# A change to a kernel

A Trainium2 kernel in raw Bass. Each change is traced through the code before it is run; then its result is given, and at the end why.

## The inputs

From the reference program:

~~~python
kernel_name = 'mk_vit_tower_postln_d2_tok_img768_r4_5e2490'
~~~

The reference program's inputs, by name, type and shape:

~~~text
x: float32 [16, 3, 96, 96]
L0_tok_conv_w: float32 [192, 3, 16, 16]
L0_tok_conv_b: float32 [192]
L0_tok_pos_table: float32 [1024, 192]
L0_attn_w_qkv: float32 [192, 576]
L0_attn_b_qkv: float32 [576]
L0_attn_w_proj: float32 [192, 192]
L0_attn_b_proj: float32 [192]
L0_ffn_ln1_g: float32 [192]
L0_ffn_ln1_b: float32 [192]
L0_ffn_in_w: float32 [576, 192]
L0_ffn_in_b: float32 [576]
L0_ffn_out_w: float32 [192, 192]
L0_ffn_out_b: float32 [192]
L0_ffn_mlp_w1: float32 [192, 768]
L0_ffn_mlp_b1: float32 [768]
L0_ffn_mlp_w2: float32 [768, 192]
L0_ffn_mlp_b2: float32 [192]
L0_ffn_ln2_g: float32 [192]
L0_ffn_ln2_b: float32 [192]
L0_ffn_gate_w: float32 [4, 192]
L0_ffn_gate_b: float32 [4]
L0_ffn_exp_w1: float32 [4, 192, 768]
L0_ffn_exp_b1: float32 [4, 768]
L0_ffn_exp_w2: float32 [4, 768, 192]
L0_ffn_exp_b2: float32 [4, 192]
L1_attn_Wq: float32 [192, 192]
L1_attn_bq: float32 [192]
L1_attn_Wk: float32 [192, 192]
L1_attn_bk: float32 [192]
L1_attn_Wv: float32 [192, 192]
L1_attn_bv: float32 [192]
L1_ffn_gumbel_weights: float32 [3]
L1_ffn_n1l_g: float32 [192]
L1_ffn_n1l_b: float32 [192]
L1_ffn_n1s_g: float32 [192]
L1_ffn_n1s_b: float32 [192]
L1_ffn_w_qkv: float32 [192, 576]
L1_ffn_w_proj: float32 [192, 192]
L1_ffn_b_proj: float32 [192]
L1_ffn_n2l_g: float32 [192]
L1_ffn_n2l_b: float32 [192]
L1_ffn_n2s_g: float32 [192]
L1_ffn_n2s_b: float32 [192]
L1_ffn_w_fc1: float32 [192, 768]
L1_ffn_b_fc1: float32 [768]
L1_ffn_w_fc2: float32 [768, 192]
L1_ffn_b_fc2: float32 [192]
~~~

## The kernel

This version passes the check below. Parts that the changes do not touch are left out, as marked.

~~~python
import numpy as np
import concourse.bass as bass
from concourse import mybir
from contextlib import ExitStack
F32 = mybir.dt.float32
F32R = mybir.dt.float32r
ALU = mybir.AluOpType
ACT = mybir.ActivationFunctionType
AX = mybir.AxisListType
IMAGES, IN_CH, SIDE_PX, PATCH = 16, 3, 96, 16
GRID = SIDE_PX // PATCH
SEQ = GRID * GRID
TOKENS = IMAGES * SEQ
DIM, HEADS, HIDDEN, EXPERTS = 192, 12, 768, 4
HEAD = DIM // HEADS
PATCH_K = IN_CH * PATCH * PATCH // 128
HALF = DIM // 2
TILE = 96
TILES = TOKENS // TILE
BLOCK = TOKENS // 2
BTILES = TILES // 2
HK = HIDDEN // 128
PAIRS = IMAGES // 2
BPAIRS = PAIRS // 2
PAIR = 2 * SEQ
SECOND = 64
ROWS = SECOND + SEQ
GROUP = 3
GROUPS = HEADS // GROUP
GK = GROUP * SEQ
GV = GROUP * HEAD
GW = GV + GROUP
HHEADS = HEADS // 2
POOL_FROM = 5
EPS = 1e-5
WARM = 5
BANK = 512
SLOT = 256
KEEP = (DIM, DIM // 2, DIM // 3)
COLS = ["A0_bq", "A0_bk", "A0_bv", "ln1_g", "ln1_b", "A1_bq", "A1_bk", "A1_bv", "ln2_g", "ln2_b",
        "A2_bq", "A2_bk", "n1l_g", "n1l_b", "n1s_g", "n1s_b", "n2l_g", "n2l_b", "n2s_g", "n2s_b"]
HCOLS = ["M", "E0", "E1", "E2", "E3", "F"]
BROWS = ["conv_b", "A0_bp", "A1_bp", "mlp_b2", "A2_bv", "A3_bp", "fc2_b"]
GATE_AT = len(BROWS) * DIM
GUM_AT = GATE_AT + EXPERTS
NROWS = GUM_AT + 3
ID_AT = 0
HM_AT = ID_AT + 128
VM_AT = HM_AT + HHEADS
AM_AT = VM_AT + GROUPS * GW
GT_AT = AM_AT + PAIR
GE_AT = GT_AT + EXPERTS * EXPERTS
NCONST = GE_AT + EXPERTS * EXPERTS
MHA = {0: 0, 1: 1, 3: 2}
ROUNDS = ["M", "E0", "E1", "E2", "E3", "F"]
X_OF = {0: 0, 1: 1, 2: 4, 3: 5}
NORM_OF = {0: "a", 2: "c", 3: "n2"}
NORM_BEHIND = {("M", 0): "ln2", ("M", 1): "ln2", ("E3", 0): "b", ("E3", 1): "b", ("F", 0): "d", ("V2", 1): "d"}
def _front(a, b):
    return [("x", X_OF[a], b), ("k", a, b), ("q", a, b), ("vt", a, b)]
def _attend(a, b, before, norm, split, then):
    s, e, t, w = [[(n, a, b, i) for i in range(BPAIRS)] for n in "SETW"]
    v = [("v", a, b, j) for j in range(2)]
    out = [] if not before else [("z2", before[1])] if before[0] == 2 else [("O", *before)]
    o = [s[0]] + out + [e[0], s[1], e[1]] + ([("p", *before)] if before else [])
    if then[-1][0] == "h" and then[0] == ("x", 2, 0):
        return o + [t[0], then[0], s[2], v[0], e[2], t[1], s[3], v[1], e[3], w[0], then[2], t[2], w[1]] + split + [
            t[3], w[2], w[3], then[3]]
    o += [t[0], s[2], v[0], e[2]] + norm + [t[1], s[3]]
    if then[-1][0] == "h":
        return o + [v[1], e[3], w[0], then[0], t[2], w[1]] + split + [t[3], w[2], ("table", "gelu"), w[3], then[2], then[3]]
    return o + [w[0], then[0], e[3], t[2], w[1]] + _residual_norm(norm) + [then[1]] + split + [
        v[1], t[3], then[2], w[2], then[3], w[3]]
def _residual_norm(norm):
    return [("nh",) + n[1:] for n in norm if n[1] in ("a", "c")]
def _hidden(rnd, b):
    return [("h", rnd, b, i) for i in range(HK // 2)]
def _order():
    o = [("c", 0), ("c", 1), ("x", 0, 0), ("x", 0, 1), ("k", 0, 0), ("q", 0, 0), ("vt", 0, 0)]
    o += _attend(0, 0, (), [], [("ws", 0, 0)], [("nop",)] + _front(0, 1)[1:])
    o += _attend(0, 1, (0, 0), [("n", "a", 0)], [("ws", 0, 1)], _front(1, 0))
    o += _attend(1, 0, (0, 1), [("n", "a", 1)], [("ws", 1, 0)], _front(1, 1))
    h = _hidden("M", 0)
    o += _attend(1, 1, (1, 0), [], [("ws", 1, 1)], [("x", 2, 0), ("nop",)] + h[0:2])
    o += [("O", 1, 1), h[2], ("p", 1, 1), ("x", 2, 1), ("s", "M", 0)]
    h = _hidden("M", 1)
    o += [("n", "ln2", 0), h[0], h[1], ("x", 3, 0), h[2], ("gate", 0), ("ws", 2, 0)]
    h = _hidden("E0", 0)
    o += [h[0], ("s", "M", 1), ("n", "ln2", 1), h[1], h[2], ("x", 3, 1), ("s", "E0", 0), ("gate", 1), ("comb",), ("ws", 2, 1)]
    o += _hidden("E0", 1) + [("ws", 3, 0)]
    for e in range(1, EXPERTS):
        if e > 1:
            o += [("s", f"E{e - 1}", 0)]
        o += _hidden(f"E{e}", 0) + [("s", f"E{e - 1}", 1)]
        if e + 2 < len(ROUNDS):
            o += [("ws", e + 2, 1)]
        h = _hidden(f"E{e}", 1)
        if e == 3:
            o += [("s", "E3", 0), ("n", "b", 0)] + h[0:2] + [("x", 4, 0), h[2]]
        elif e == 1:
            o += [("ct",), h[0], ("cb", 0), h[1], ("cb", 1), h[2], ("branches",)]
        else:
            o += h
        if e + 3 < len(ROUNDS):
            o += [("ws", e + 3, 0)]
    o += [("k", 2, 0), ("q", 2, 0), ("table", "exp"), ("s2", 0), ("e2", 0), ("s", "E3", 1), ("t2", 0), ("z2", 0),
          ("n", "b", 1), ("x", 4, 1), ("p", 2, 0), ("k", 2, 1), ("q", 2, 1), ("n", "c", 0), ("s2", 1), ("x", 5, 0), ("e2", 1), ("nh", "c", 0)]
    o += _front(3, 0)[1:] + [("t2", 1)]
    o += _attend(3, 0, (2, 1), [("n", "c", 1)], [], _front(3, 1))
    h = _hidden("F", 0)
    o += _attend(3, 1, (3, 0), [("n", "n2", 0)], [], [("x", 6, 0), ("nop",)] + h[0:2])
    o += [("O", 3, 1), h[2], ("p", 3, 1), ("n", "n2", 1), ("s", "F", 0), ("x", 6, 1), ("n", "d", 0)]
    o += _hidden("F", 1) + _hidden("V1", 1) + [("s", "F", 1)] + _hidden("V2", 1) + [("s", "V1", 1), ("s", "V2", 1)]
    o += [("n", "d", 1)]
    with_statistics = []
    for p in o:
        with_statistics.append(p)
        if p[0] == "p" and p[1] in NORM_OF:
            with_statistics.append(("st", NORM_OF[p[1]], p[2]))
        elif p[1:] in NORM_BEHIND and p[0] == "s":
            with_statistics.append(("st", NORM_BEHIND[p[1:]], p[2]))
    return with_statistics
ORDER = _order()
SPLIT_X = [(2, 0), (2, 1), (3, 0), (3, 1), (6, 0), (6, 1)]
def _vector_order():
    o = list(ORDER)
    def move(piece, behind):
        o.remove(piece)
        o.insert(o.index(behind) + 1, piece)
    move(("h", "M", 0, 2), ("p", 1, 1))
    move(("h", "F", 0, 2), ("p", 3, 1))
    move(("st", "d", 0), ("x", 6, 1))
    move(("s", "E0", 0), ("comb",))
    move(("h", "M", 0, 0), ("W", 1, 1, 3))
    move(("h", "E3", 1, 1), ("x", 4, 0))
    for a in MHA:
        for b in range(2):
            move(("S", a, b, 3), ("W", a, b, 0))
    return o
def _scalar_order():
    o = list(ORDER)
    h = ("h", "M", 0, 0)
    o.remove(h)
    o.insert(o.index(("T", 1, 1, 3)) + 1, h)
    o.insert(o.index(("T", 1, 1, 2)) + 1, ("table", "gelu"))
    return o
VECTOR_ORDER = _vector_order()
SCALAR_ORDER = _scalar_order()
IDLE = {
    ("x", 2, 1): 3, ("x", 3, 0): 2, ("x", 3, 1): 2, ("s", "E0", 0): 8, ("h", "E1", 0, 0): 3, ("k", 2, 0): 2, ("s2", 0): 4,
    ("z2", 0): 2, ("x", 4, 1): 2, ("s2", 1): 4, ("k", 3, 0): 5, ("z2", 1): 3, ("T", 1, 1, 3): 2, ("T", 3, 1, 3): 8,
    ("h", "F", 0, 1): 2, ("s", "F", 0): 6, ("x", 6, 1): 2, ("h", "F", 1, 0): 9, ("s", "V1", 1): 3, ("s", "V2", 1): 4,
    ("h", "V2", 1, 0): 2, ("h", "V2", 1, 1): 2, ("h", "V2", 1, 2): 2, ("h", "V1", 1, 0): 2, ("h", "V1", 1, 1): 2,
    ("h", "V1", 1, 2): 2,
}
def _emptying(piece):
    kind = piece[0]
    if kind == "x":
        return 0 if piece[1:] in SPLIT_X else 2 if piece[1] in GAINS else 1
    if kind in ("k", "q", "vt", "h"):
        return 2
    if kind == "O":
        return 2
    if kind == "v":
        return GROUP
    return 1 if kind in ("c", "p", "gate", "ct", "cb", "s2", "t2", "z2") else None
GAINS = {1: (("ln1_g", "ln1_b"),) * 2, 3: (("ln2_g", "ln2_b"),) * 2,
         5: (("n1l_g", "n1l_b"), ("n1s_g", "n1s_b")), 6: (("n2l_g", "n2l_b"), ("n2s_g", "n2s_b"))}
TURNS = [p for p in ORDER if _emptying(p) is not None]
TURN = {p: i for i, p in enumerate(TURNS)}
EMPTIED = {}
# ... lines 172 to 175 left out
def _numbered(kind):
    return {p: i for i, p in enumerate([p for p in ORDER if p[0] == kind])}
HIDDEN_NO, SECOND_NO, SPLIT_NO, VALUES_NO = _numbered("h"), _numbered("s"), _numbered("ws"), _numbered("v")
NORMS = {"a": 2, "ln2": 1, "b": 1, "c": 2, "n2": 1, "d": 1}
LAST_NORM = ("d", 1)
NORM_NO, NORMED_FIRST, NORMED = {}, {}, {}
_at = 0
for _p in [p for p in ORDER if p[0] in ("n", "nh")]:
    _at += BTILES
    NORMED[_p[1:]] = _at
# ... lines 186 to 188 left out
WIDTH = {"V1": KEEP[1], "V2": KEEP[2]}
RESIDUAL_AT = {("c", 0): ("A0", 0), ("c", 1): ("A0", 1)}
for _b in range(2):
    RESIDUAL_AT[("nh", "a", _b)] = ("A1", _b)
    RESIDUAL_AT[("p", 1, _b)] = ("M", _b)
    RESIDUAL_AT[("n", "ln2", _b)] = ("E", _b)
    RESIDUAL_AT[("n", "b", _b)] = ("A2", _b)
    RESIDUAL_AT[("nh", "c", _b)] = ("A3", _b)
    RESIDUAL_AT[("n", "n2", _b)] = ("F", _b)
RESIDUAL_NO = {RESIDUAL_AT[p]: i for i, p in enumerate([p for p in ORDER if p in RESIDUAL_AT])}
def tower(nc, x, conv_w, pos, qkv0, proj0, inw, outw, mw1, mw2, ew1, ew2, eb2, gw, qkv2, qkv3, proj3,
          fw1, fw2, cols, hcols, brows, const, out):
    ctx = ExitStack()
    with ctx:
        def sb(name, shape, dt=F32):
            return ctx.enter_context(nc.sbuf_tensor(name, shape, dt))
        def sem(name):
            return ctx.enter_context(nc.semaphore(name))
# ... lines 207 to 226 left out
        idle = sb("idle", [128, 1])
# ... lines 228 to 230 left out
        KB = keys[0:HALF, :].rearrange("p (a i h m) -> p a i h m", a=2, i=IMAGES, h=HHEADS)
        H = sb("H", [TILE, TILES, DIM])
        RB = sb("RB", [TILE, TILES, DIM])
        Y = sb("Y", [TILE, TILES, DIM])
        NRM = sb("NRM", [TILE, TILES, DIM])
        XT = sb("XT", [HALF, 2, TOKENS])
        XS = [sb(f"XT_{part}", [HALF, 2, TOKENS], F32R) for part in ("hi", "lo")]
        VT3 = sb("VT3", [HALF, 2, IMAGES // 2, GROUP * SEQ])
        QT = sb("QT", [HALF, 2, TOKENS])
        KT = sb("KT", [HALF, 2, TOKENS])
        OT = KT
# ... lines 242 to 244 left out
        V = values[0:GK, :].rearrange("p (i g w) -> p i g w", i=IMAGES, g=GROUPS)
        conv_sb = values[:, 0:PATCH_K * DIM].rearrange("p (k c) -> p k c", k=PATCH_K)
        pos_sb = values[0:TILE, PATCH_K * DIM:(PATCH_K + TILES) * DIM].rearrange("p (t c) -> p t c", t=TILES)
        XP = values[0:PAIR, 0:PAIRS * DIM].rearrange("p (t c) -> p t c", t=PAIRS)
        P = sb("P", [ROWS, 2, HEADS, SEQ])
        PT = sb("PT", [GK, 2, GROUPS, ROWS])
        O = sb("O", [ROWS, BPAIRS, DIM])
# ... lines 252 to 262 left out
        L = sb("L", [TILE, TILES, EXPERTS])
        LX = sb("LX", [TILE, TILES, EXPERTS])
        LE = sb("LE", [TILE, TILES, EXPERTS])
# ... lines 266 to 268 left out
        comb = sb("comb", [TILE, TILES, EXPERTS])
        combT = QT[0:EXPERTS, 0, :]
        G = [ctx.enter_context(nc.psum_tensor(f"G{i}", [128, 2, BANK], F32)) for i in range(2)]
        R = ctx.enter_context(nc.psum_tensor("R", [128, 4, BANK], F32))
        R_slots = R[:, :, :].rearrange("p b n -> p (b n)")
        h_dram = nc.dram_tensor("h_scratch", [TOKENS, DIM], F32).ap()
        def gslots(turn, parts, n):
            g = G[TURN[turn] % 2][0:parts, :, :].rearrange("p b n -> p (b n)")
            return g.rearrange("p (s c) -> p s c", c=SLOT)[:, 0:n, 0:DIM]
        def gbanks(turn, parts, n):
            return G[TURN[turn] % 2][0:parts, :, 0:n]
        def bt(b):
            return slice(b * BTILES, (b + 1) * BTILES)
        def bc(b):
            return slice(b * BLOCK, (b + 1) * BLOCK)
        def col(name, half):
            return cols_sb[:, COLS.index(name), half:half + 1]
        def row(name, parts, n):
            i = BROWS.index(name)
            return brows_sb[0:parts, i * DIM:(i + 1) * DIM].unsqueeze(1).broadcast_to([parts, n, DIM])
        LOADS = [f"x{t}" for t in range(BTILES + 1)] + ["conv_w", "pos", "brows", "const", "cols", "qkv0", "qkv1", "qkv2", "qkv3", "proj0",
# ... lines 290 to 312 left out
        hid_hi, hid_lo = sem("hid_hi"), sem("hid_lo")
# ... lines 314 to 328 left out
        def wait_full(eng, turn):
            eng.wait_ge(full, TURN[turn] + 1)
        def wait_emptied(eng, turn):
            if turn[0] == "x" and turn[1:] in SPLIT_X:
                n = 2 * (SPLIT_X.index(turn[1:]) + 1)
                eng.wait_ge(xs_hi, n)
                eng.wait_ge(xs_sum, n)
                return
            eng.wait_ge(emptied[TURN[turn] % 2], EMPTIED[turn])
        def pair_no(a, b, t):
            return (2 * MHA[a] + b) * BPAIRS + t
        def wait_hid_free(eng, rnd, b):
            n = HIDDEN_NO["h", rnd, b, 0]
            before = [h for h in list(HIDDEN_NO)[:n] if HID_AT[h[1], h[2]] == HID_AT[rnd, b]]
            if before:
                eng.wait_ge(rfull, BTILES * (SECOND_NO["s", before[-1][1], before[-1][2]] + 1))
        def wait_slot_free(eng, r, i):
            if r >= 2 and i == 0:
                wait_full(eng, ("h", ROUNDS[r - 2], 1, HK // 2 - 1))
            elif r >= 2:
                eng.wait_ge(rfull, BTILES * (SECOND_NO["s", ROUNDS[r - 2], 1] + 1))
# ... lines 350 to 352 left out
            def load(name, dst, src):
                sp.dma_start(dst, src).then_inc(loaded[name], 16)
            def load_raw(i, src):
                if i >= 2:
                    sp.wait_ge(ws_hi, i - 1)
                    sp.wait_ge(ws_lo, i - 1)
                sp.dma_start(raw[i % 2][:], src).then_inc(raw_loaded[i % 2], 16)
# ... lines 360 to 396 left out
        def _(pe):
            mm, tr = nc.tensor.matmul, nc.tensor.transpose
            def idle(piece, bank):
                for i in range(IDLE.get(piece, 0)):
                    mm(bank[:, 0:128], ident, ident, start=True, stop=True)
            def claim(turn):
                if TURN[turn] >= 2:
                    wait_emptied(pe, TURNS[TURN[turn] - 2])
                idle(turn, G[TURN[turn] % 2][:, 0, :])
            def mm_split(o, w, m, start, stop):
                mm(o, w[0], m[0], start=start, stop=False)
                mm(o, w[0], m[1], start=False, stop=False)
                return mm(o, w[1], m[0], start=False, stop=stop)
            def patches(b):
                if b == 0:
                    pe.wait_ge(loaded["conv_w"], 16)
                g = gslots(("c", b), TILE, BTILES)
                for t in range(BTILES):
                    if b == 0 or t == 0:
                        pe.wait_ge(loaded[f"x{b * BTILES + t}"], 16)
                    for k in range(PATCH_K):
                        last = mm(g[:, t, :], xp_sb[:, b, t, k, :], conv_sb[:, k, :],
                                  start=(k == 0), stop=(k == PATCH_K - 1))
                last.then_inc(full, 1)
# ... lines 421 to 438 left out
            def project(n, a, b):
                claim((n, a, b))
                if n == "k":
                    pe.wait_ge(loaded[f"qkv{a}"], 16)
                    wait_emptied(pe, ("x", X_OF[a], b))
                g = gbanks((n, a, b), HALF, BLOCK)
                at = {"q": 0, "k": DIM, "vt": 2 * DIM}[n]
                for i in range(2):
                    for k in range(2):
                        last = mm(g[:, i, :], qkv_sb[a][:, k, at + i * HALF:at + (i + 1) * HALF], XT[:, k, bc(b)],
                                  start=(k == 0), stop=(k == 1))
                last.then_inc(full, 1)
            def project_out(a, b):
# ... lines 452 to 458 left out
                claim(turn)
                wait_emptied(pe, ("z2", b) if a == 2 else ("O", a, b))
                g = gslots(turn, TILE, BTILES)
                for t in range(BTILES):
# ... lines 463 to 466 left out
            def values_of(a, b, j):
                turn = ("v", a, b, j)
                claim(turn)
                wait_emptied(pe, ("vt", a, b))
                g = gslots(turn, GK, 4)
                for i in range(4):
                    for k in range(2):
                        last = tr(g[:, i, k * HALF:(k + 1) * HALF], VT3[:, k, 4 * j + i, :], ident[0:HALF, 0:HALF])
                last.then_inc(full, 1)
            def scores(a, b, t):
# ... lines 477 to 485 left out
                for s in range(2):
                    i = 2 * (b * BPAIRS + t) + s
                    for k in range(2):
                        last = mm(R[SECOND * s:SECOND * s + SEQ, n % 2, k * HHEADS * SEQ:(k + 1) * HHEADS * SEQ],
                                  QT[:, k, i * SEQ:(i + 1) * SEQ],
                                  KB[:, k, i, :, :].rearrange("p h m -> p (h m)"), start=True, stop=True)
                last.then_inc(scored, 1)
            def transpose_probs(a, b, t):
                n = pair_no(a, b, t)
                if n >= 1:
                    pe.wait_ge(pt_ready, n)
                idle(("T", a, b, t), R[:, 2, :])
                if a == 0:
                    pe.wait_ge(shifted, n + 1)
# ... lines 500 to 506 left out
            def mix(a, b, t):
# ... lines 508 to 516 left out
                for s in range(2):
                    for g in range(GROUPS):
                        last = mm(R[SECOND * s:SECOND * s + SEQ, 3, g * GW:(g + 1) * GW],
                                  PT[:, n % 2, g, SECOND * s:SECOND * s + SEQ],
                                  V[:, 2 * (b * BPAIRS + t) + s, g, :], start=True, stop=True)
                last.then_inc(mixed, 1)
            def transpose_out(a, b):
                turn = ("O", a, b)
                claim(turn)
                pe.wait_ge(o_ready, pair_no(a, b, BPAIRS))
                g = gbanks(turn, HALF, BPAIRS * 2 * SECOND)
                for t in range(BPAIRS):
                    for k in range(2):
                        last = tr(g[:, k, 2 * SECOND * t:2 * SECOND * t + ROWS], O[:, t, k * HALF:(k + 1) * HALF], ident[0:ROWS, 0:ROWS])
                last.then_inc(full, 1)
            def hidden(rnd, b, i):
                r = ROUNDS.index("F" if rnd in WIDTH else rnd)
                turn = ("h", rnd, b, i)
                claim(turn)
                if i == 0:
                    pe.wait_ge(ws_hi, 2 * r + 1)
                    pe.wait_ge(ws_lo, 2 * r + 1)
                    n = SPLIT_X.index(({"M": 2, "F": 6, "V1": 6, "V2": 6}.get(rnd, 3), b)) + 1
                    pe.wait_ge(xs_hi, 2 * n)
                    pe.wait_ge(xs_lo, n)
                g = gbanks(turn, 128, BLOCK)
                w = w_parts[r % 2][0]
                keep = WIDTH.get(rnd, HALF)
                for u in range(2):
                    at = (2 * i + u) * 128
                    for k in range(1 if rnd in WIDTH else 2):
                        last = mm_split(g[:, u, :], [p[0:keep, k, at:at + 128] for p in w],
                                        [p[0:keep, k, bc(b)] for p in XS], k == 0, k == 1 or rnd in WIDTH)
                last.then_inc(full, 1)
            def second(rnd, b):
                r = ROUNDS.index("F" if rnd in WIDTH else rnd)
                no = SECOND_NO["s", rnd, b]
                before = [s for s in list(SECOND_NO)[:no] if s[2] == b]
                if before:
                    pe.wait_ge(rfree, BTILES * (SECOND_NO[before[-1]] + 1))
                idle(("s", rnd, b), R[:, 2 * b, :])
                pe.wait_ge(ws_hi, 2 * r + 2)
                pe.wait_ge(ws_lo, 2 * r + 2)
                h = HIDDEN_NO["h", rnd, b, HK // 2 - 1] + 1
                pe.wait_ge(hid_hi, h)
                pe.wait_ge(hid_lo, h)
                width = WIDTH.get(rnd, DIM)
                src = hid[HID_AT[rnd, b]]
                for t in range(BTILES):
                    at = 2 * BANK * b + SLOT * t
                    for k in range(HK):
                        if rnd in WIDTH:
                            both = R_slots[0:TILE, at:at + 2 * width].rearrange("p (u c) -> p u c", u=2)
                            hi, lo = [p[:, k, t * TILE:(t + 1) * TILE] for p in src]
                            mm(both, hi, w_both[r % 2][1][:, k, :, 0:width], start=(k == 0), stop=False)
                            last = mm(R_slots[0:TILE, at:at + width], lo, w_parts[r % 2][1][0][:, k, 0:width],
                                      start=False, stop=(k == HK - 1))
                            continue
                        last = mm_split(R_slots[0:TILE, at:at + width], [p[:, k, t * TILE:(t + 1) * TILE] for p in src],
                                        [p[:, k, 0:width] for p in w_parts[r % 2][1]], k == 0, k == HK - 1)
                    last.then_inc(rfull, 1)
            def gate(b):
                pe.wait_ge(loaded["gw"], 16)
                wait_emptied(pe, ("x", 3, b))
                claim(("gate", b))
                for t in range(BTILES):
                    at = b * BLOCK + t * TILE
                    for k in range(2):
                        last = mm(gbanks(("gate", b), TILE, BTILES * EXPERTS)[:, 0, t * EXPERTS:(t + 1) * EXPERTS],
                                  XT[:, k, at:at + TILE], gw_sb[:, k, :], start=(k == 0), stop=(k == 1))
                last.then_inc(full, 1)
            def transpose_comb():
                pe.wait_ge(comb_ready, 1)
                claim(("ct",))
                g = gbanks(("ct",), EXPERTS, BLOCK)
                for t in range(TILES):
                    at = (t % BTILES) * TILE
                    last = tr(g[:, t // BTILES, at:at + TILE], comb[:, t, :], ident[0:TILE, 0:TILE])
                last.then_inc(full, 1)
            def expert_biases(b):
                if b == 0:
                    pe.wait_ge(loaded["eb2"], 16)
                    wait_emptied(pe, ("ct",))
                claim(("cb", b))
                for t in range(BTILES):
                    at = b * BLOCK + t * TILE
                    last = mm(gslots(("cb", b), TILE, BTILES)[:, t, :], combT[:, at:at + TILE], eb2_sb[:],
                              start=True, stop=True)
                last.then_inc(full, 1)
            def single_scores(b):
                claim(("s2", b))
                wait_emptied(pe, ("k", 2, b))
                wait_emptied(pe, ("q", 2, b))
                g = gbanks(("s2", b), PAIR, BLOCK)
                for t in range(BPAIRS):
                    at = b * BLOCK + t * PAIR
                    for k in range(2):
                        last = mm(g[:, 0, t * PAIR:(t + 1) * PAIR], QT[:, k, at:at + PAIR], KT[:, k, at:at + PAIR],
                                  start=(k == 0), stop=(k == 1))
                last.then_inc(full, 1)
            def single_transpose(b):
                pe.wait_ge(single, 2 * b + 2)
                claim(("t2", b))
                g = gbanks(("t2", b), PAIR, BLOCK)
                for t in range(BPAIRS):
                    last = tr(g[:, 0, t * PAIR:(t + 1) * PAIR], P1[b][:, t, :], ident[0:PAIR, 0:PAIR])
                last.then_inc(full, 1)
            def single_mix(b):
                claim(("z2", b))
                wait_emptied(pe, ("t2", b))
                pe.wait_ge(xp_loaded[b], 16)
                g = gbanks(("z2", b), HALF, BLOCK)
                for t in range(BPAIRS):
                    for k in range(2):
                        last = mm(g[:, k, t * PAIR:(t + 1) * PAIR], XP[:, b * BPAIRS + t, k * HALF:(k + 1) * HALF],
                                  P1T[:, b * BPAIRS + t, :], start=True, stop=True)
                last.then_inc(full, 1)
            pe.wait_ge(warm_set, 1)
            for i in range(WARM):
                mm(R[0:HALF, 2, 0:BLOCK], QT[:, 0, 0:HALF], QT[:, 0, 0:BLOCK], start=True, stop=True)
            for kind, *at in ORDER:
                if kind == "c":
# ... lines 639 to 650 left out
                    mix(*at)
                elif kind == "O":
                    transpose_out(*at)
                elif kind == "p":
                    project_out(*at)
                elif kind == "h":
                    hidden(*at)
                elif kind == "s":
                    second(*at)
                elif kind == "gate":
                    gate(*at)
                elif kind == "ct":
                    transpose_comb()
                elif kind == "cb":
                    expert_biases(*at)
                elif kind == "s2":
                    single_scores(*at)
                elif kind == "t2":
                    single_transpose(*at)
                elif kind == "z2":
                    single_mix(*at)
        @block.scalar
        def _(act):
            A = nc.scalar.activation
            def out_of(turn, ins):
                ins.then_inc(emptied[TURN[turn] % 2], 1)
            def channels(k, b):
# ... lines 678 to 681 left out
                g = gbanks(turn, HALF, BLOCK)
                split = (k, b) in SPLIT_X
                dst = (XS[0] if split else XT)[:, :, bc(b)]
                if not split and k not in GAINS:
                    out_of(turn, A(dst, g, ACT.Copy))
                    return
                for a in range(2):
# ... lines 689 to 691 left out
                    else:
                        ins = [(ACT.Copy, {})]
                    if split and a == 1:
                        act.wait_ge(xs_sum, 2 * SPLIT_X.index((k, b)) + 1)
                    ins = A(dst[:, a, :], g[:, a, :], ins[0][0], **ins[0][1])
                    if split:
                        ins.then_inc(xs_hi, 1)
                    else:
                        out_of(turn, ins)
            def value_channels(a, b):
                turn = ("vt", a, b)
                n = VALUES_NO["v", a, b, 0]
                if n:
                    wait_full(act, list(VALUES_NO)[n - 1])
                wait_full(act, turn)
                for k in range(2):
                    out_of(turn, A(VT3[:, k, :, :].rearrange("p i (r m) -> p i r m", r=GROUP),
                                   gbanks(turn, HALF, BLOCK)[:, k, :].rearrange("p (i m) -> p i m", m=SEQ)
                                   .unsqueeze(2).broadcast_to([HALF, IMAGES // 2, GROUP, SEQ]), ACT.Copy))
            def keys_or_queries(n, a, b):
                turn = (n, a, b)
                wait_full(act, turn)
                g = gbanks(turn, HALF, BLOCK)
                for i in range(2):
                    dst = (KT if n == "k" else QT)[:, i, bc(b)]
                    if a == 3:
                        out_of(turn, A(dst, g[:, i, :], ACT.Copy))
                    else:
                        out_of(turn, A(dst, g[:, i, :], ACT.Identity, bias=col(f"A{a}_b{n}", i)))
            def weights(a, b, t):
                n = pair_no(a, b, t)
                p = P[:, n % 2, :, :].rearrange("p h m -> p (h m)")
                scale = HEAD ** -0.5
                if a == 0:
                    act.wait_ge(scored, n + 1)
                    if n >= 2:
                        act.wait_ge(turned, n - 1)
                    A(p, R[0:ROWS, n % 2, 0:HEADS * SEQ], ACT.Square, bias=1.0, scale=scale).then_inc(shifted, 1)
                else:
                    act.wait_ge(shifted, n + 1)
                    A(p, p, ACT.Exp, scale=scale).then_inc(probs, 1)
            def copy_transposed(a, b, t):
                n = pair_no(a, b, t)
                act.wait_ge(turned, n + 1)
                if n >= 2:
                    act.wait_ge(mixed, n - 1)
                dst, src = PT[:, n % 2, :, :].rearrange("p g r -> p (g r)"), R[0:GK, 2, 0:GROUPS * ROWS]
                (A(dst, src, ACT.Identity, bias=1.0) if a == 0 else A(dst, src, ACT.Copy)).then_inc(pt_ready, 1)
            def values_of(a, b, j):
                turn = ("v", a, b, j)
                wait_full(act, turn)
                src = gslots(turn, GK, 4).rearrange("p i (g c) -> p i g c", g=GROUPS)
                at = b * IMAGES // 2 + 4 * j
                for h in range(GROUP):
                    ch = slice(h * HEAD, (h + 1) * HEAD)
                    out_of(turn, A(V[:, at:at + 4, :, ch], src[:, :, :, ch], ACT.Identity, bias=0.0,
                                   scale=vmask[:, 0, h * HEAD:h * HEAD + 1]))
            def attention_out(a, b):
                turn = ("O", a, b)
                wait_full(act, turn)
                for k in range(2):
                    src = gbanks(turn, HALF, BPAIRS * 2 * SECOND)[:, k, :].rearrange("p (i r) -> p i r", r=SECOND)[:, :, 0:SEQ]
                    dst = OT[:, k, bc(b)].rearrange("p (i m) -> p i m", m=SEQ)
                    out_of(turn, A(dst, src, ACT.Copy) if a == 3 else
                           A(dst, src, ACT.Identity, bias=col(f"A{a}_bv", k)))
            def gelu(rnd, b, i):
# ... lines 758 to 760 left out
                if n == 0:
                    act.wait_ge(loaded["hcols"], 16)
                if n >= 2:
                    act.wait_ge(hid_lo, n - 1)
                wait_full(act, turn)
                bias = HCOLS.index("F" if rnd in WIDTH else rnd)
                for u in range(2):
                    out_of(turn, A(tmp[:, u, :], gbanks(turn, 128, BLOCK)[:, u, :], ACT.Gelu,
                                   bias=hcols_sb[:, bias, 2 * i + u:2 * i + u + 1]))
                if rnd in WIDTH:
                    return
                wait_emptied(act, turn)
                if i == 0:
                    wait_hid_free(act, rnd, b)
                dst = hid[HID_AT[rnd, b]][0][:, 2 * i:2 * i + 2, :]
                if (rnd, b) in BRANCH:
                    j = BRANCH[rnd, b]
                    A(dst, tmp, ACT.Identity, bias=0.0, scale=gum[:, j:j + 1]).then_inc(hid_hi, 1)
                else:
# ... lines 780 to 786 left out
            act.wait_ge(loaded["const"], 16)
            A(idle[:], const_sb[:, 0:1], ACT.Exp)
            act.wait_ge(loaded["brows"], 16)
            for kind, *at in SCALAR_ORDER:
# ... lines 791 to 798 left out
                elif kind == "E":
                    weights(*at)
                elif kind == "table":
                    A(idle[:], const_sb[:, 0:1], {"exp": ACT.Exp, "gelu": ACT.Gelu}[at[0]])
                elif kind == "T":
                    copy_transposed(*at)
                elif kind == "O":
                    attention_out(*at)
                elif kind == "h":
                    gelu(*at)
                elif kind == "comb":
                    act.wait_ge(logit_diff, 1)
                    A(LE[:], LX[:], ACT.Tanh).then_inc(logit_tanh, 1)
                elif kind == "ct":
                    wait_full(act, ("ct",))
                    out_of(("ct",), A(combT.rearrange("p (b t) -> p b t", b=2), gbanks(("ct",), EXPERTS, BLOCK), ACT.Copy))
                elif kind == "e2":
                    b = at[0]
                    p = P1[b]
                    act.wait_ge(single, 2 * b + 1)
                    A(p, p, ACT.Exp, scale=DIM ** -0.5).then_inc(single_exp, 1)
                elif kind == "t2":
                    turn, b = ("t2", at[0]), at[0]
                    wait_full(act, turn)
                    out_of(turn, A(P1T[:, b * BPAIRS:(b + 1) * BPAIRS, :].rearrange("p t m -> p (t m)"),
                                   gbanks(turn, PAIR, BLOCK)[:, 0, :], ACT.Copy))
                elif kind == "z2":
                    turn = ("z2", at[0])
                    wait_full(act, turn)
                    out_of(turn, A(OT[:, :, bc(at[0])], gbanks(turn, HALF, BLOCK), ACT.Copy))
        @block.vector
        def _(dve):
            v = nc.vector
            steps = [0]
            def link(ins):
                ins.then_inc(dve_step, 1)
                steps[0] += 1
                dve.wait_ge(dve_step, steps[0])
            def out_of(turn, ins):
                ins.then_inc(emptied[TURN[turn] % 2], 1)
            def wait_resid(stage, b):
                dve.wait_ge(resid, RESIDUAL_NO[stage, b] + 1)
            def row_statistics(src, ts):
                for t in ts:
                    v.bn_stats(bst[:, t, :], src[:, t, :]).then_inc(dve_step, 1)
                    steps[0] += 1
            def deviations(norm, ts):
                for t in ts:
                    v.bn_aggr(mv[:, t, :], bst[:, t, :]).then_inc(dve_step, 1)
                    steps[0] += 1
                dve.wait_ge(dve_step, steps[0])
                at = slice(ts[0], ts[-1] + 1)
                var = mv[:, at, 1]
                if NORMS[norm] == 2:
                    link(v.tensor_scalar(shifted_var[:, 1, at], var, 1.0 + EPS, EPS * EPS, ALU.mult, ALU.add))
                v.tensor_scalar(shifted_var[:, 0, at], var, EPS, None, ALU.add).then_inc(stats, 1)
            def statistics(norm, b):
                ts = range(b * BTILES, (b + 1) * BTILES)
                if norm in NORM_OF.values():
                    a = {n: a for a, n in NORM_OF.items()}[norm]
                    wait_emptied(dve, ("p", a, b))
                    row_statistics(Y, ts)
                else:
                    rnd = [r for r, n in NORM_BEHIND.items() if n == norm and r[1] == b][0]
                    dve.wait_ge(rfree, BTILES * (SECOND_NO["s", *rnd] + 1))
                    row_statistics(RB if norm == "b" else Y, ts[2:])
                dve.wait_ge(dve_step, steps[0])
                deviations(norm, ts[2:] if (norm, b) == LAST_NORM else ts)
            def normalise_tiles(dst, src, i, ts):
                for t in ts:
                    v.tensor_scalar(dst[:, t, :], src[:, t, :], mv[:, t, 0:1], rs[:, i, t:t + 1],
                                    ALU.subtract, ALU.mult).then_inc(normed, 1)
            def normalise(norm, b, residual=False):
                src = RB if norm == "b" else Y
                if norm in ("a", "c"):
# ... lines 874 to 883 left out
            def patch_rows(b):
                if b == 0:
                    dve.wait_ge(loaded["pos"], 16)
                    dve.wait_ge(loaded["brows"], 16)
                    link(v.tensor_tensor(pos_sb, pos_sb, row("conv_b", TILE, TILES), ALU.add))
                wait_full(dve, ("c", b))
                out_of(("c", b), v.tensor_tensor(H[:, bt(b), :], gslots(("c", b), TILE, BTILES), pos_sb[:, bt(b), :], ALU.add))
# ... lines 891 to 907 left out
            def spread_keys(a, b):
                if a == 0:
                    dve.wait_ge(loaded["const"], 16)
                wait_emptied(dve, ("k", a, b))
                src = KT[:, :, bc(b)].rearrange("p a (i m) -> p a i m", m=SEQ)
                for h in range(POOL_FROM):
                    v.tensor_scalar(KB[:, :, b * IMAGES // 2:(b + 1) * IMAGES // 2, h, :], src,
                                    const_sb[0:HALF, HM_AT + h:HM_AT + h + 1], None, ALU.mult).then_inc(kb_dve, 1)
            def weights(a, b, t):
                n = pair_no(a, b, t)
                dve.wait_ge(scored, n + 1)
                s = R[0:ROWS, n % 2, 0:HEADS * SEQ].rearrange("p (h m) -> p h m", m=SEQ)
                link(v.tensor_reduce(mx[:, n % 2, :], s, AX.X, ALU.max))
                dve.wait_ge(turned, n - 1)
                v.tensor_tensor(P[:, n % 2, :, :], s, mx[:, n % 2, :].unsqueeze(2).broadcast_to([ROWS, HEADS, SEQ]),
                                ALU.subtract).then_inc(shifted, 1)
            def normalise_mixed(a, b, t):
                n = pair_no(a, b, t)
                dve.wait_ge(mixed, n + 1)
                o = R[0:ROWS, 3, 0:GROUPS * GW].rearrange("p (g w) -> p g w", w=GW)
                link(v.reciprocal(rden[:, n % 2, :, :], o[:, :, GV:GW]))
                if t == 0 and n > 0:
                    wait_full(dve, ("O", (0, 1, 3)[(n - 1) // PAIRS], (n - 1) % PAIRS // BPAIRS))
                v.tensor_tensor(O[:, t, :].rearrange("p (g s d) -> p g s d", g=GROUPS, s=GROUP),
                                o[:, :, 0:GV].rearrange("p g (s d) -> p g s d", s=GROUP),
                                rden[:, n % 2, :, :].unsqueeze(3).broadcast_to([ROWS, GROUPS, GROUP, HEAD]),
                                ALU.mult).then_inc(o_ready, 1)
            def add_projection(a, b):
                turn = ("p", a, b)
                wait_full(dve, turn)
                wait_resid(f"A{a}", b)
                out_of(turn, v.tensor_tensor(Y[:, bt(b), :], gslots(turn, TILE, BTILES), RB[:, bt(b), :], ALU.add))
            def hidden_lower(rnd, b, i):
                n = HIDDEN_NO["h", rnd, b, i]
                tmp = hid_tmp[:, n % 2, :]
                if rnd in WIDTH:
                    wait_emptied(dve, ("h", rnd, b, i))
                    if i == 0:
                        wait_hid_free(dve, rnd, b)
                    j = BRANCH[rnd, b]
                    v.tensor_scalar(hid[HID_AT[rnd, b]][0][:, 2 * i:2 * i + 2, :].rearrange("p u t -> p (u t)"), tmp,
                                    gum[:, j:j + 1], None, ALU.mult).then_inc(hid_hi, 1)
                dve.wait_ge(hid_hi, n + 1)
                hi, lo = [p[:, 2 * i:2 * i + 2, :].rearrange("p u t -> p (u t)") for p in hid[HID_AT[rnd, b]]]
                if (rnd, b) in BRANCH:
                    j = BRANCH[rnd, b]
                    v.scalar_tensor_tensor(out=lo, in0=tmp, scalar=gum[:, j:j + 1], in1=hi.bitcast(F32), op0=ALU.mult,
                                           op1=ALU.subtract).then_inc(hid_lo, 1)
                else:
                    v.tensor_tensor(lo, tmp, hi.bitcast(F32), ALU.subtract).then_inc(hid_lo, 1)
            def weight_upper(r, i):
                dve.wait_ge(raw_loaded[i], 16 * (r + 1))
                wait_slot_free(dve, r, i)
                v.tensor_copy(w_parts[r % 2][i][0], raw[i][:]).then_inc(ws_hi, 1)
            def second_sum(rnd, b):
                no = SECOND_NO["s", rnd, b]
                width = WIDTH.get(rnd, DIM)
                norm = NORM_BEHIND.get((rnd, b))
                for i in range(BTILES):
                    t = b * BTILES + i
                    if i == 2 and norm:
                        dve.wait_ge(rfree, BTILES * no + 2)
                        row_statistics(RB if norm == "b" else Y, range(t - 2, t))
# ... lines 971 to 978 left out
                    if rnd in ("M", "F"):
                        if i == 0:
                            wait_resid(rnd, b)
                        ins = v.tensor_tensor(Y[:, t, :], ps, RB[:, t, :], ALU.add)
                    elif rnd in WIDTH:
                        if i == 0:
                            dve.wait_ge(rfree, BTILES * no)
# ... lines 986 to 988 left out
                    else:
                        e = int(rnd[1])
                        if i == 0:
# ... lines 992 to 995 left out
                            if e == 1:
                                wait_emptied(dve, ("cb", b))
                        ins = v.scalar_tensor_tensor(out=RB[:, t, :], in0=ps, scalar=comb[:, t, e:e + 1],
                                                     in1=RB[:, t, :], op0=ALU.mult, op1=ALU.add)
                    ins.then_inc(rfree, 1)
            EE = EXPERTS * EXPERTS
            def logits(b):
                turn = ("gate", b)
                wait_full(dve, turn)
                out_of(turn, v.tensor_tensor(
                    L[:, bt(b), :], gbanks(turn, TILE, BTILES * EXPERTS)[:, 0, :].rearrange("p (t e) -> p t e", e=EXPERTS),
                    brows_sb[0:TILE, GATE_AT:GATE_AT + EXPERTS].unsqueeze(1).broadcast_to([TILE, BTILES, EXPERTS]), ALU.add))
            def rank():
                wait_emptied(dve, ("gate", 0))
                wait_emptied(dve, ("gate", 1))
                link(v.tensor_reduce(lm[:, 0, :], L[:], AX.X, ALU.max))
                link(v.tensor_tensor(LX[:], L[:], lm[:, 0, :].unsqueeze(2).broadcast_to([TILE, TILES, EXPERTS]),
# ... lines 1013 to 1026 left out
            def combine_weights():
                dve.wait_ge(logit_tanh, 1)
                v.scalar_tensor_tensor(out=comb[:], in0=LE[:], scalar=1.0, in1=L[:], op0=ALU.add,
                                       op1=ALU.mult).then_inc(comb_ready, 1)
                dve.wait_ge(comb_ready, 1)
            def single_softmax(b):
                wait_full(dve, ("s2", b))
                pairs = slice(b * BPAIRS, (b + 1) * BPAIRS)
                p = P1[b]
                out_of(("s2", b), v.tensor_tensor(
                    p, gbanks(("s2", b), PAIR, BLOCK)[:, 0, :].rearrange("p (t m) -> p t m", m=PAIR),
                    amask.unsqueeze(1).broadcast_to([PAIR, BPAIRS, PAIR]), ALU.add))
                wait_emptied(dve, ("s2", b))
                link(v.tensor_reduce(st1[:, 0, pairs], p, AX.X, ALU.max))
                v.tensor_tensor(p, p, st1[:, 0, pairs].unsqueeze(2).broadcast_to([PAIR, BPAIRS, PAIR]),
# ... lines 1042 to 1050 left out
            for kind, *at in VECTOR_ORDER:
# ... lines 1052 to 1088 left out
                elif kind == "cb":
                    b = at[0]
                    dve.wait_ge(rfree, BTILES * (SECOND_NO["s", "E0", b] + 1))
                    wait_full(dve, ("cb", b))
                    out_of(("cb", b), v.tensor_tensor(RB[:, bt(b), :], gslots(("cb", b), TILE, BTILES), RB[:, bt(b), :], ALU.add))
# ... lines 1094 to 1096 left out
        def _(pool):
            g = nc.gpsimd
            steps = [0]
            def link(ins):
                ins.then_inc(pool_step, 1)
                steps[0] += 1
                pool.wait_ge(pool_step, steps[0])
            def residual(stage, b):
                def add(first, second):
                    return g.tensor_tensor(RB[:, bt(b), :], first[:, bt(b), :], second, ALU.add)
                def small(i):
                    return browss[0:TILE, i, :].unsqueeze(1).broadcast_to([TILE, BTILES, DIM])
# ... lines 1109 to 1131 left out
            def spread_keys(a, b):
                wait_emptied(pool, ("k", a, b))
                src = KT[:, :, bc(b)].rearrange("p a (i m) -> p a i m", m=SEQ)
                for h in range(POOL_FROM, HHEADS):
                    g.tensor_scalar(KB[:, :, b * IMAGES // 2:(b + 1) * IMAGES // 2, h, :], src,
                                    const_sb[0:HALF, HM_AT + h:HM_AT + h + 1], None, ALU.mult).then_inc(kb_pool, 1)
            def inverse_deviation(norm, b):
                n = NORMS[norm]
                parts = [(0, BTILES)] if (norm, b) != LAST_NORM else [(0, 2), (2, BTILES)]
                for i, (lo, hi) in enumerate(parts):
                    at = slice(b * BTILES + lo, b * BTILES + hi)
                    pool.wait_ge(stats, NORM_NO[norm, b] + 1 + i)
                    g.tensor_tensor(rs[:, 0:n, at], shifted_var[:, 0:n, at], mhalf[:, 0:n, lo:hi], ALU.pow).then_inc(rstd, 1)
            def weight_lower(r, i):
                pool.wait_ge(ws_hi, SPLIT_NO["ws", r, i] + 1)
                hi, lo = w_parts[r % 2][i]
                g.tensor_tensor(lo, raw[i][:], hi.bitcast(F32), ALU.subtract).then_inc(ws_lo, 1)
            def set_ones():
                ones = vmask[:, :, GV:GW].unsqueeze(1).broadcast_to([GK, IMAGES, GROUPS, GROUP])
                g.tensor_copy(V[:, :, :, GV:GW], ones).then_inc(ones_set, 1)
# ... lines 1152 to 1191 left out
HID_AT = {(r, b): b for r in ROUNDS for b in range(2)}
HID_AT["V1", 1], HID_AT["V2", 1] = 0, 1
BRANCH = {("F", 1): 0, ("V1", 1): 1, ("V2", 1): 2}
# ... lines 1195 to 1213 left out
def _position_ids(n, side=32):
    boundaries = np.arange(1.0 / side, 1.0, 1.0 / side, dtype=np.float32)
    frac = np.arange(0.0, 1.0 - 1e-06, 1.0 / n, dtype=np.float32)
    at = np.searchsorted(boundaries, frac, side="right")
    return (at[:, None] * side + at).reshape(-1)
def kernel(**inputs):
# ... lines 1220 to 1222 left out
    def channels(w):
        return w.reshape(2, HALF, -1).transpose(1, 0, 2)
    def hidden(w):
        return w.reshape(HK, 128, -1).transpose(1, 0, 2)
# ... lines 1227 to 1255 left out
    for name, v in ins.items():
        v = np.ascontiguousarray(v)
        arrays["in_" + name] = v
        args.append(nc.dram_tensor("in_" + name, v.shape, mybir.dt.from_np(v.dtype), kind="ExternalInput").ap())
    res = nc.dram_tensor("out_dram", (TOKENS, DIM), F32, kind="ExternalOutput").ap()
# ... lines 1261 to 1264 left out
~~~

## The check

Each version is built for the chip and then run in the instruction-level simulator with its race detector on. The run must end, and the outputs must be finite and agree with the reference within bounds. A version can fail by a data race, a semaphore race, a deadlock, NaN or inf, wrong values, a read of memory that it has not written, or a refusal by the build. The simulator fills memory that was never written with NaN and refuses most reads of bytes that still belong to an earlier tile.

## Change 1, to the kernel above

~~~diff
--- before.py
+++ after.py
@@ -68,7 +68,7 @@
             t[3], w[2], w[3], then[3]]
     o += [t[0], s[2], v[0], e[2]] + norm + [t[1], s[3]]
     if then[-1][0] == "h":
-        return o + [v[1], e[3], w[0], then[0], t[2], w[1]] + split + [t[3], w[2], ("table", "gelu"), w[3], then[2], then[3]]
+        return o + [w[0], then[0], e[3], t[2], v[1], w[1]] + split + [t[3], ("table", "gelu"), w[2], then[2], w[3], then[3]]
     return o + [w[0], then[0], e[3], t[2], w[1]] + _residual_norm(norm) + [then[1]] + split + [
         v[1], t[3], then[2], w[2], then[3], w[3]]
 def _residual_norm(norm):
@@ -86,8 +86,9 @@
     h = _hidden("M", 1)
     o += [("n", "ln2", 0), h[0], h[1], ("x", 3, 0), h[2], ("gate", 0), ("ws", 2, 0)]
     h = _hidden("E0", 0)
-    o += [h[0], ("s", "M", 1), ("n", "ln2", 1), h[1], h[2], ("x", 3, 1), ("s", "E0", 0), ("gate", 1), ("comb",), ("ws", 2, 1)]
-    o += _hidden("E0", 1) + [("ws", 3, 0)]
+    o += [h[0], ("s", "M", 1), ("n", "ln2", 1), h[1], h[2], ("x", 3, 1), ("s", "E0", 0), ("gate", 1), ("ws", 2, 1)]
+    h = _hidden("E0", 1)
+    o += h[0:2] + [("comb",), h[2], ("ws", 3, 0)]
     for e in range(1, EXPERTS):
         if e > 1:
             o += [("s", f"E{e - 1}", 0)]
@@ -104,12 +105,12 @@
         if e + 3 < len(ROUNDS):
             o += [("ws", e + 3, 0)]
     o += [("k", 2, 0), ("q", 2, 0), ("table", "exp"), ("s2", 0), ("e2", 0), ("s", "E3", 1), ("t2", 0), ("z2", 0),
-          ("n", "b", 1), ("x", 4, 1), ("p", 2, 0), ("k", 2, 1), ("q", 2, 1), ("n", "c", 0), ("s2", 1), ("x", 5, 0), ("e2", 1), ("nh", "c", 0)]
+          ("n", "b", 1), ("x", 4, 1), ("p", 2, 0), ("k", 2, 1), ("q", 2, 1), ("n", "c", 0), ("x", 5, 0), ("s2", 1), ("e2", 1), ("nh", "c", 0)]
     o += _front(3, 0)[1:] + [("t2", 1)]
     o += _attend(3, 0, (2, 1), [("n", "c", 1)], [], _front(3, 1))
     h = _hidden("F", 0)
     o += _attend(3, 1, (3, 0), [("n", "n2", 0)], [], [("x", 6, 0), ("nop",)] + h[0:2])
-    o += [("O", 3, 1), h[2], ("p", 3, 1), ("n", "n2", 1), ("s", "F", 0), ("x", 6, 1), ("n", "d", 0)]
+    o += [("O", 3, 1), h[2], ("p", 3, 1), ("n", "n2", 1), ("s", "F", 0), ("x", 6, 1), ("last tile", "F", 0), ("n", "d", 0)]
     o += _hidden("F", 1) + _hidden("V1", 1) + [("s", "F", 1)] + _hidden("V2", 1) + [("s", "V1", 1), ("s", "V2", 1)]
     o += [("n", "d", 1)]
     with_statistics = []
@@ -129,9 +130,11 @@
         o.insert(o.index(behind) + 1, piece)
     move(("h", "M", 0, 2), ("p", 1, 1))
     move(("h", "F", 0, 2), ("p", 3, 1))
-    move(("st", "d", 0), ("x", 6, 1))
+    move(("s", "F", 0), ("x", 6, 1))
+    move(("st", "d", 0), ("s", "F", 0))
     move(("s", "E0", 0), ("comb",))
     move(("h", "M", 0, 0), ("W", 1, 1, 3))
+    move(("h", "F", 0, 0), ("W", 3, 1, 3))
     move(("h", "E3", 1, 1), ("x", 4, 0))
     for a in MHA:
         for b in range(2):
@@ -148,8 +151,8 @@
 SCALAR_ORDER = _scalar_order()
 IDLE = {
     ("x", 2, 1): 3, ("x", 3, 0): 2, ("x", 3, 1): 2, ("s", "E0", 0): 8, ("h", "E1", 0, 0): 3, ("k", 2, 0): 2, ("s2", 0): 4,
-    ("z2", 0): 2, ("x", 4, 1): 2, ("s2", 1): 4, ("k", 3, 0): 5, ("z2", 1): 3, ("T", 1, 1, 3): 2, ("T", 3, 1, 3): 8,
-    ("h", "F", 0, 1): 2, ("s", "F", 0): 6, ("x", 6, 1): 2, ("h", "F", 1, 0): 9, ("s", "V1", 1): 3, ("s", "V2", 1): 4,
+    ("z2", 0): 2, ("x", 4, 1): 2, ("s2", 1): 4, ("k", 3, 0): 5, ("z2", 1): 3,
+    ("h", "F", 0, 1): 2, ("s", "F", 0): 4, ("x", 6, 1): 2, ("h", "F", 1, 0): 3, ("s", "V1", 1): 3, ("s", "V2", 1): 4,
     ("h", "V2", 1, 0): 2, ("h", "V2", 1, 1): 2, ("h", "V2", 1, 2): 2, ("h", "V1", 1, 0): 2, ("h", "V1", 1, 1): 2,
     ("h", "V1", 1, 2): 2,
 }
@@ -548,13 +551,14 @@
                         last = mm_split(g[:, u, :], [p[0:keep, k, at:at + 128] for p in w],
                                         [p[0:keep, k, bc(b)] for p in XS], k == 0, k == 1 or rnd in WIDTH)
                 last.then_inc(full, 1)
-            def second(rnd, b):
+            def second(rnd, b, last_tile=False):
                 r = ROUNDS.index("F" if rnd in WIDTH else rnd)
                 no = SECOND_NO["s", rnd, b]
                 before = [s for s in list(SECOND_NO)[:no] if s[2] == b]
                 if before:
                     pe.wait_ge(rfree, BTILES * (SECOND_NO[before[-1]] + 1))
-                idle(("s", rnd, b), R[:, 2 * b, :])
+                if not last_tile:
+                    idle(("s", rnd, b), R[:, 2 * b, :])
                 pe.wait_ge(ws_hi, 2 * r + 2)
                 pe.wait_ge(ws_lo, 2 * r + 2)
                 h = HIDDEN_NO["h", rnd, b, HK // 2 - 1] + 1
@@ -562,7 +566,10 @@
                 pe.wait_ge(hid_lo, h)
                 width = WIDTH.get(rnd, DIM)
                 src = hid[HID_AT[rnd, b]]
+                apart = ("last tile", rnd, b) in ORDER
                 for t in range(BTILES):
+                    if apart and (t == BTILES - 1) != last_tile:
+                        continue
                     at = 2 * BANK * b + SLOT * t
                     for k in range(HK):
                         if rnd in WIDTH:
@@ -657,6 +664,8 @@
                     hidden(*at)
                 elif kind == "s":
                     second(*at)
+                elif kind == "last tile":
+                    second(*at, last_tile=True)
                 elif kind == "gate":
                     gate(*at)
                 elif kind == "ct":
@@ -767,7 +776,7 @@
                 for u in range(2):
                     out_of(turn, A(tmp[:, u, :], gbanks(turn, 128, BLOCK)[:, u, :], ACT.Gelu,
                                    bias=hcols_sb[:, bias, 2 * i + u:2 * i + u + 1]))
-                if rnd in WIDTH:
+                if rnd in WIDTH and i > 0:
                     return
                 wait_emptied(act, turn)
                 if i == 0:
@@ -940,10 +949,8 @@
             def hidden_lower(rnd, b, i):
                 n = HIDDEN_NO["h", rnd, b, i]
                 tmp = hid_tmp[:, n % 2, :]
-                if rnd in WIDTH:
+                if rnd in WIDTH and i > 0:
                     wait_emptied(dve, ("h", rnd, b, i))
-                    if i == 0:
-                        wait_hid_free(dve, rnd, b)
                     j = BRANCH[rnd, b]
                     v.tensor_scalar(hid[HID_AT[rnd, b]][0][:, 2 * i:2 * i + 2, :].rearrange("p u t -> p (u t)"), tmp,
                                     gum[:, j:j + 1], None, ALU.mult).then_inc(hid_hi, 1)
~~~

### Trace

1. The diff in order.
 - `_attend`, branch `then[-1][0] == "h"`: only `_attend(3, 1, ...)` reaches it. Pieces v1, x(6,0), e3, t2, table, h0 and w3 change places, which touches G turns, act order and PE order.
 - `("comb",)` moves between h(E0,1,1) and h(E0,1,2).
 - `("x",5,0)` goes ahead of `("s2",1)`, which changes G turns.
 - `("last tile","F",0)` is new, placed after x(6,1).
 - Vector moves: s(F,0) behind x(6,1), st(d,0) behind that, h(F,0,0) behind W(3,1,3).
 - IDLE counts shrink.
 - `second` splits off its last tile (R bank 1, `rfull`).
 - `gelu`/`hidden_lower`: the upper half of V1/V2 with i == 0 moves from DVE to act (`hid`, `hid_hi`, `wait_hid_free`).

2. `_attend(3,1)`. New tail: w0, x(6,0), e3, t2, v1, w1, t3, table, w2, h0, w3, h1. Turns run p(3,0), v0, x(6,0), v1, h0, h1. The claim of h0 waits on x(6,0), index 4 in SPLIT_X, so `xs_hi >= 10` and `xs_sum >= 10`; v1 waits on v0; h1 waits on v1. `TURN` and G's parity are recomputed from the list. Could act's x(6,0) ahead of e3 lock up? Act's second half waits on `xs_sum`; DVE runs W0, S3 (moved behind W0), x(6,0), and S3 needs only `scored` and `turned` of t1, both issued earlier by PE. No cycle. w2 is the first mix to need images 12 to 15, which v1 supplies, and v1 still precedes it.

3. h0 before w3 on PE, and h(F,0,0) behind W3 on DVE. PE's h0 needs x(6,0), already ahead of W1 on DVE. Act's h(F,0,2) waits for `hid_lo` of h(F,0,0); DVE reaches that after W3, and W3 needs PE's w3, which follows h0 without depending on it. PE's O needs `o_ready` from W3. The chain advances. The gelu table switch comes after e3, the last Exp.

4. `comb`. Act: h(E0,1,0), h(E0,1,1), Tanh, h(E0,1,2). DVE: the same h pieces, `combine_weights`, s(E0,0), h(E0,1,2). DVE waits `logit_tanh`, which act reaches after two gelus; those need `hid_lo` only up to h(E0,0,2) at most. `rank` is partly left out, so where `logit_diff` rises is not guessed at. PE's ct comes later and waits `comb_ready`; s(E0,0) still stands before s(E0,1) on DVE, so `rfree` keeps its numbering. Closed.

5. x(5,0) before s2(1). PE's x(5,0) waits on normalisation c of block 0, which stands before s2(1) on DVE. New turns: q(2,1), x(5,0), s2(1), k(3,0). s2(1) still waits for both k(2,1) and q(2,1). x(5,0) writes XT block 0, whose readers k(2,0) and q(2,0) were issued on PE long before; act waits `full` of x(5,0). The Trainium skill's tensor engine page states that matmuls complete in program order, so this count covers them. Closed.

6. Last tile. `at = 2*BANK*b + SLOT*t` with b = 0 gives 0, 256, 512: tiles 0 and 1 in bank 0, tile 2 in bank 1. The first call issues t = 0, 1; the second, after x(6,1), t = 2. `rfull` still rises three times before s(F,1). Could DVE's x(6,1) ahead of s(F,0) stall? PE's x(6,1) claims behind h(F,0,2), emptied by act, so no `rfree` is needed. `second_sum` reaches tile 2 after x(6,1) on DVE, and PE issues it after x(6,1). st(d,0) then waits `rfree` for all three tiles. `_emptying` gives None for the new kind, and `_numbered("s")` ignores it. The printed act chain falls through; part of the DVE chain is left out.

7. IDLE. Fewer warm-up matmuls remove writes into scratch banks only; no retained value depends on them.

8. V1/V2 with i == 0. Act now runs `wait_emptied(act, turn)`, `wait_hid_free(act, rnd, b)`, then `A(dst, tmp, ACT.Identity, ... scale=gum...).then_inc(hid_hi, 1)`, the same call as for (F,1). DVE's `wait_hid_free` is removed, but DVE first waits `hid_hi >= n + 1` for i = 0, which act raises only after that wait, so later DVE writes to `hid` are covered.

9. Numbering of `hid_hi`. With F(1) ending at count c: V1 pieces are c+1 (act), c+2 and c+3 (DVE), and V2's first is c+4 (act). Is each increment ordered after the one before it?
 - c+1 follows act's own c; fine.
 - c+2: DVE has waited `hid_hi >= c+1`; fine.
 - c+3: same engine, after the wait for c+2; fine.
 - c+4 on act, against c+3 on DVE: see next step.

10. Waits of act before c+4, V2 i = 0. V2(0) has n = c+3 as index, so `act.wait_ge(hid_lo, n - 1)` is `hid_lo >= c+2`: this covers V1(1)'s lower half, not V1(2). `wait_full` of V2(0): PE claims behind V1(1), emptied by act; PE's s(F,1) just before waits for `hid_lo` of F(1,2) and older `rfree`. `wait_hid_free` for V2: `HID_AT["V2", 1]` is 1, so the earlier user is (F,1), and it waits `rfull` of s(F,1), which again needs only F. `wait_emptied(act, V2(0))` is act's own work. None of these contains DVE's V1(2) multiply.

11. The consequence. DVE at V1(2): `v.tensor_scalar(...).then_inc(hid_hi, 1)`, then `dve.wait_ge(hid_hi, n + 1)`, that is `hid_hi >= c+3`. If act's V2(0) increment lands while the count is c+2, this wait is met by act's increment instead of DVE's own, and the lower half would read `hi` before the multiply finished. On durations the DVE multiply probably finishes before act's two Gelus and Identity, so values may come out right, but no semaphore fixes that. Before the change every V1 and V2 increment came from DVE, and F(1)'s last from act was waited for first, so this mixture is new. Does V1(0) have the same hole? F(1,2) is act's own increment, so no.

12. Weighing. Steps 2 to 7 leave no deadlock or lost tile in the printed lines. The fault that stands is step 10: the increments of `hid_hi` by DVE for V1(2) and by act for V2(0) are unordered while DVE's wait can be met by either. The forecast is that the race detector reports a semaphore race on `hid_hi`; the stale read of `hi` is the data side of the same fault and needs an unlucky schedule.

Verdict before the run: it fails with a semaphore race (chance of passing: 22 in 100).

### Result

The version failed with a semaphore race.

~~~text
SemaphoreRace: Activation (I-3324) increments semaphore 143:hid_hi from 39 to 40 and is not ordered after DVE (I-4062)'s wait for it >= 39, which can be met by DVE (I-4060) (incremented it to 39) and also by this update: on hardware the wait may pass after either.
~~~

## Trying a fix

Steps 10 and 11 found this: c is 36, act's I-3324 is V2(0)'s increment to 40, and DVE's I-4060 and I-4062 are V1(2)'s increment to 39 and its wait. Act must wait for `hid_hi` of 39, its `n`, before that increment.

~~~diff
--- before.py
+++ after.py
@@ -779,4 +779,6 @@
                 if rnd in WIDTH and i > 0:
                     return
+                if rnd in WIDTH:
+                    act.wait_ge(hid_hi, n)
                 wait_emptied(act, turn)
                 if i == 0:
~~~

Act's increment to 40 now follows the increment to 39 that DVE's wait counts. V1(0) waits for 36, act's own count. No cycle appears: DVE's V1(2) needs act's earlier Gelus only, and stands before V2(0). DVE's increment to 41 follows its wait for 40. The remaining risk is a later fault in the V2 rounds or the last normalisation, which the stopped run may have hidden. Chance of passing: 88 in 100.

The patched version passed the check.

The run confirms that `act.wait_ge(hid_hi, n)` removes the race in the simulator; the patched version was not run on a chip. It cures the fault and gives up the overlap of act's V2(0) Identity with DVE's V1(2) multiply. For V1(0) it is redundant. "Act must wait for `hid_hi` of 39" is too strong: a wait of act for `hid_lo >= n` would also order the increment, since DVE raises `hid_lo` to 39 only after its wait for `hid_hi >= 39`. "Act's earlier Gelus only" is false: DVE's V1(2) also follows act's V1(0) Identity, through `hid_hi`.

## Why change 1 failed

For a wait for at least a count, an increment that it did not count is safe when it is ordered after that wait, or after the increments that the wait counted. This is how the checker judges a count; its message names only the first of the two orders. Before the change, DVE made every V1 and V2 increment in its own order, under `if rnd in WIDTH:`.

On a chip the wait guards DVE's read of its own write. The Trainium skill's vector engine page says the pipeline drain does not make such a read safe. Whether act's two Gelus and Identity ever overtake the multiply was not run.

The trace in hindsight. The forecast before the run was right. Step 10 decided it, listing the waits in front of act's V2 i = 0 increment and finding none that covers DVE's V1 i = 2 multiply. Step 4 left `rank` open, and part of the DVE dispatch is left out; the patched version keeps the moved `comb` and the split last tile, so both doubts are settled for the simulator. Step 11's remark that DVE "probably finishes" first is a guess about durations, not run. No second fault showed; the `wait_hid_free` that step 8 followed is still absent from DVE's `hidden_lower` in the patched version.

To carry over. When a change hands some increments of a shared counting semaphore to another engine, take each wait on that count and check that the other engine's next increment is ordered after it, or after the increments it counts. A wait on an older piece, such as `hid_lo >= n - 1`, can fall one short.
